# A change to a kernel

A Trainium2 kernel in raw Bass. Each change is traced through the code before it is run; then its result is given, and at the end why.

## The inputs

From the reference program:

~~~python
kernel_name = 'mk_prb_d2_jaxref_r8_7497d0'
~~~

The reference program's inputs, by name, type and shape:

~~~text
L0_attn_x: float32 [1, 2048, 128]
L0_attn_wq: float32 [1024, 128]
L0_attn_w_kv_down: float32 [64, 128]
L0_attn_w_k_up: float32 [1024, 64]
L0_attn_w_v_up: float32 [1024, 64]
L0_attn_wo: float32 [128, 1024]
L0_ffn_weight: float32 [128, 128]
L0_ffn_ln_gamma: float32 [128]
L0_ffn_ln_beta: float32 [128]
L1_attn_q_weight: float32 [128, 16, 8]
L1_attn_v_weight: float32 [128, 16, 8]
L1_attn_out_w: float32 [128, 128]
L1_attn_out_b: float32 [128]
L1_ffn_cn_w1: float32 [128, 128]
L1_ffn_cn_b1: float32 [128]
L1_ffn_cn_w2: float32 [128, 64]
L1_ffn_cn_b2: float32 [64]
L1_ffn_cn_w3: float32 [64, 32]
L1_ffn_cn_b3: float32 [32]
L1_ffn_cn_w4: float32 [32, 1]
L1_ffn_cn_b4: float32 [1]
L1_ffn_gc_w1: float32 [128, 64]
L1_ffn_gc_b1: float32 [64]
L1_ffn_gc_w2: float32 [64, 32]
L1_ffn_gc_b2: float32 [32]
L1_ffn_gc_w3: float32 [32, 1]
L1_ffn_gc_b3: float32 [1]
L1_ffn_adaptive_range: float32 [1]
~~~

## The kernel

This version passes the check below. Parts that the changes do not touch are left out, as marked.

~~~python
from contextlib import ExitStack
import concourse.bass as bass
from concourse import mybir
F32 = mybir.dt.float32
BF16 = mybir.dt.bfloat16
F16 = mybir.dt.float16
I32 = mybir.dt.int32
ALU = mybir.AluOpType
ACT = mybir.ActivationFunctionType
AX = mybir.AxisListType
P = 128
S = 2048
D = 128
H = 16
HD = 64
L = 64
PAIRS = H // 2
CH = 512
NCH = S // CH
NT = S // P
UNITS = sum((4 * c + 4) // 2 for c in range(NCH))
LAG = 3
WORK_BANKS, FIRST_WORK_BANKS = 4, 3
# ... lines 24 to 30 stand in the diff
LCOLS = 2 * L + 2
LOW = L + 2
TWIST_SIGNS = (1.0, -1.0, -1.0, 1.0)
NEG = -1.0e30
# ... lines 35 to 40 left out
PIECES = [(t, k, min(CH, (t + 1) * P - k)) for t in range(NT) for k in range(0, (t + 1) * P, CH)]
MAXES = len(PIECES)
PER_SLOT = 2
AHEAD = 13
ROPES = 2 * NCH
TURN_LAG, OUT_LAG = 2, 4
SLOTS = 2 * UNITS
TOTAL = PAIRS * SLOTS
# ... lines 49 to 58 stand in the diff
Z_MAX_AT, Z_SCALE_AT, Z_CLIP_AT = (64, 66, 68, 70), (104, 106, 108, 110), (105, 107, 109, 111)
# ... lines 60 to 63 left out
def rope_of_slot(w, lag):
    ahead, at = divmod(w - lag, SLOTS)
# ... lines 66 to 71 left out
    first, second = [], []
# ... lines 73 to 77 left out
    for swapped in range(2):
# ... lines 79 to 104 left out
for _places in WORKS:
    for _kind, _a, _e, _ in _places[0] + _places[1]:
        if _kind == "out":
            FFN_ADDED[_e // 2 * NCH + _a + 1] = _seen
# ... lines 109 to 115 stand in the diff
            return ctx.enter_context(nc.sbuf_tensor(name, shape, dt))
        def ps(name, shape):
            return ctx.enter_context(nc.psum_tensor(name, shape, F32))
        def sem(name):
            return ctx.enter_context(nc.semaphore(name))
        ST = ps("ST", [P, 2, CH])
        WK = ps("WK", [P, WORK_BANKS, CH])
        OO = ps("OO", [P, 2, CH])
        OU, RS = OO[:, 0, :], OO[:, 1, :]
        X = sb("X", [P, NT, D])
        XN = sb("XN", [P, NT, D])
        ACC = sb("ACC", [P, NT, D])
        XNT = sb("XNT", [P, S])
        XH = sb("XH", [P, S], F16)
        XL = sb("XL", [P, S], F16)
        LT = sb("LT", [P, S], F16)
# ... lines 132 to 141 stand in the diff
        CO = sb("CO", [P, cols.shape[1]])
        RW = sb("RW", [P, D])
        QS = sb("QS", [P, 2, S], F16)
        QM = sb("QM", [HD + 1, 2, S], F16)
        KK = sb("KK", [P, 2, S], F16)
        KL = sb("KL", [HD + 1, 2, S], F16)
        SG = sb("SG", [P, 4, S], F16)
        PR = sb("PR", [P, PBUF, 2, CH])
        PL = sb("PL", [P, PBUF, 2, CH], F16)
        ON = sb("ON", [P, NT, 2, L])
        OTH = sb("OTH", [P, 2, CH], F16)
        OTL = sb("OTL", [P, 2, CH], F16)
# ... lines 154 to 156 left out
        MT = sb("MT", [4, 2, P], F16)
        ST6 = sb("ST6", [P, NT, 6])
        MV = sb("MV", [P, NT, 2])
# ... lines 160 to 179 stand in the diff
        WM = sb("WM", [P, CH])
        EPSC = sb("EPSC", [P, 2])
        WT = sb("WT", [P, 2 * D])
        M1 = sb("M1", [P, 2, D])
        RAW = PR[:, :, :, :].rearrange("p b j n -> p (b j n)")
        WQ = RAW[:, 0:WCOLS]
        WKU = RAW[:, WCOLS:2 * WCOLS]
        WV = ON[0:HD, 0:H // 2, :, :].rearrange("p t j l -> p (t j) l")
        WO = PL[0:HD, :, :, :].bitcast(F32).rearrange("p b j n -> p (b j n)").rearrange("p (h m) -> p h m", h=H)
        Z = XN
        ZT = XNT
        RB = XN[:, :, :].rearrange("p (b t) d -> p b (t d)", b=RB_BUFS)
        RB0 = ACC[:, :, :].rearrange("p (b t) d -> p b (t d)", b=RB_BUFS)
# ... lines 193 to 197 left out
        TH = PL[:, :, :, :].bitcast(F32).rearrange("p b j n -> p b (j n)")
# ... lines 199 to 205 stand in the diff
        E4 = (ST[:, 0, :], ST[:, 1, :], LAST_BANKS[0], LAST_BANKS[2])
        NB = (OU, RS, LAST_BANKS[1], LAST_BANKS[3])
        PH = PR[:, :, :, :].bitcast(BF16).rearrange("p b j (n two) -> p b j n two", two=2)[:, :, :, :, 1]
        def mat(n, rows_=P, cols_=D):
            return MA[0:rows_, n * D:n * D + cols_]
# ... lines 211 to 217 stand in the diff
        pool = sem("pool_chain")
        var_ready, std_ready = sem("var_ready"), sem("std_ready")
        xn_ready, xnt_ready, xt_copied = sem("xn_ready"), sem("xnt_ready"), sem("xt_copied")
        split_ready, am_ready = sem("split_ready"), sem("am_ready")
        am_turned, dg_ready, am_spread = sem("am_turned"), sem("dg_ready"), sem("am_spread")
        score_scale = sem("score_scale")
        gg_copied, gg_peaks, z_peaks, ffn_added = sem("gg_copied"), sem("gg_peaks"), sem("z_peaks"), sem("ffn_added")
        rd_ready, var2_ready, std2_ready = sem("rd_ready"), sem("var2_ready"), sem("std2_ready")
        iv_ready, wd_scaled, wd_high = sem("iv_ready"), sem("wd_scaled"), sem("wd_high")
        wd_ready, w0_high, w0_ready = sem("wd_ready"), sem("w0_high"), sem("w0_ready")
        latt_ready, latt_high, latt_used = sem("latt_ready"), sem("latt_high"), sem("latt_used")
        lats_ready, lats_used = sem("lats_ready"), sem("lats_used")
        gg_ready, gg_scale, gg_high, gg_used = sem("gg_ready"), sem("gg_scale"), sem("gg_high"), sem("gg_used")
        w_scaled, w_high, w_low = sem("w_scaled"), sem("w_high"), sem("w_low")
        const_ready, kl_ready, mask_ready = sem("const_ready"), sem("kl_ready"), sem("mask_ready")
        rd2_ready, z_scaled = sem("rd2_ready"), sem("z_scaled")
        z_ready, zt_ready, zt_copied = sem("z_ready"), sem("zt_ready"), sem("zt_copied")
# ... lines 235 to 238 left out
        rope_product, rope_swapped = sem("rope_product"), sem("rope_swapped")
# ... lines 240 to 245 stand in the diff
        mt_copied, mrow_stacked = sem("mt_copied"), [sem("mrow_stacked0"), sem("mrow_stacked1")]
        scores_ready, probs_ready = sem("scores_ready"), sem("probs_ready")
# ... lines 248 to 258 left out
        s0_ready, biased = sem("s0_ready"), sem("biased")
# ... lines 260 to 265 stand in the diff
            return BANKS[n]
# ... lines 267 to 272 left out
        def bank_read(kind, a, e):
            if kind == "rope":
                return rope_product, e // 2 * (2 * ROPES) + a + 1
            if kind == "max":
                return piece_done, e * MAXES + a + 1
# ... lines 278 to 284 stand in the diff
                return ffn_added, a + 1
# ... lines 286 to 289 left out
        def _(sp):
            for c in range(NCH):
# ... lines 292 to 304 stand in the diff
            sp.dma_start(WO[:, :, :], woT.rearrange("(h d) m -> d h m", d=HD)).then_inc(g_in, 16)
            sp.dma_start(MA[:, EARLY_MATS * D:], mats[:, EARLY_MATS * D:]).then_inc(rest_in, 16)
            def stack(pair_, slot, half):
                cs, n = slice(half * 2 * CH, (half + 1) * 2 * CH), pair_ * ROPES + (half + 1) * NCH
# ... lines 309 to 354 stand in the diff
                mrow(2 * i, 3)
                mrow(2 * i + 1, 0)
                mrow(2 * i + 1, 1)
# ... lines 358 to 379 left out
            for c in range(NCH):
                sp.wait_ge(y_done, c + 1)
                sp.dma_start(out.rearrange("(t p) d -> p t d", p=P)[:, 4 * c:4 * c + 4, :],
                             X[:, 4 * c:4 * c + 4, :]).then_inc(stored, 16)
            sp.wait_ge(stored, 16 * NCH)
        @block.tensor
        def _(pe):
            def tile_T(src_tile, c, n, bank):
# ... lines 388 to 409 stand in the diff
                mm.then_inc(am_spread, 1)
            def latent(c):
                pe.wait_ge(wd_ready, 1)
                pe.wait_ge(split_ready, c + 1)
                cs = slice(c * CH, (c + 1) * CH)
                pe.matmul(LAT_BANKS[c], WDH[:, :], XH[:, cs], start=True, stop=False)
                pe.matmul(LAT_BANKS[c], WDH[:, :], XL[:, cs], start=False, stop=False)
# ... lines 417 to 422 stand in the diff
                                          IDH[:, :])
                    mm.then_inc(lats_ready, 1)
            def net(k, n):
                if k:
                    pe.wait_ge(m1_copied, k)
                lhs, rhs = ((mat(V1), mat(Q1)), (M1[:, 0, :], mat(WO1T)), (mat(Q1T), M1[:, 1, :]))[k]
# ... lines 429 to 435 stand in the diff
                                   start=True, stop=True, skip_group_check=True)
                mm.then_inc(gg_ready, 1)
            def ffn_transposes(c):
                pe.wait_ge(z_scaled, 4 * c + 4)
                pe.wait_ge(latt_used, min(c + 1, NCH - 1))
                if c == NCH - 1:
                    pe.wait_ge(zt_copied, 1)
# ... lines 443 to 445 left out
            def ffn(c, n):
                pe.wait_ge(wf_ready, 1)
                pe.wait_ge(z_ready, c + 1)
                for t in range(4):
                    mm = pe.matmul(WK[:, bank_of(n), t * P:(t + 1) * P],
                                   ZT[:, (4 * c + t) * P:(4 * c + t + 1) * P], WT[:, P:2 * P],
                                   start=True, stop=True, skip_group_check=True)
                mm.then_inc(ffn_ready, 1)
            def rope(kind, c, n, block_, swapped=0):
# ... lines 455 to 461 stand in the diff
                    pe.matmul(bank, w(WQH), XL[:, cs], start=False, stop=False)
                    mm = pe.matmul(bank, w(WQL), XH[:, cs], start=False, stop=True)
                else:
                    pe.matmul(bank, w(WKH), LT[:, cs], start=True, stop=False)
                    mm = pe.matmul(bank, w(WKL), LT[:, cs], start=False, stop=True)
                mm.then_inc(rope_ready, 1)
# ... lines 468 to 472 left out
            def mrow(c, n, e):
                if c:
                    pe.wait_ge(best_ready, e * (NCH - 1) + c)
                else:
                    pe.wait_ge(piece_done, e * MAXES + 4)
                pe.transpose(WK[0:4, bank_of(n), 0:P], NM[:, 4 * c:4 * c + 4] if c else MP[:, 0:4, 0], mat(IDENT))\
                    .then_inc(mrow_ready, 1)
# ... lines 480 to 620 left out
            for n, (kind, a) in enumerate(PROLOGUE):
                if n >= FIRST_WORK_BANKS:
                    was, b = PROLOGUE[n - FIRST_WORK_BANKS]
                    pe.wait_ge({"rope": rope_product, "max": piece_done, "mrow": mt_copied}[was], b + 1)
                if kind == "rope":
# ... lines 626 to 632 stand in the diff
                        pe.wait_ge(split_ready, c + 1)
# ... lines 634 to 660 stand in the diff
                        scores(g, 0)
# ... lines 662 to 666 left out
            pe.wait_ge(acc_ready, PAIRS * NCH)
# ... lines 668 to 699 left out
        def _(v):
            chain = [0]
            def link(ins):
                chain[0] += 1
                ins.then_inc(dve, 1)
                v.wait_ge(dve, chain[0])
# ... lines 706 to 729 left out
            v.tensor_tensor(RD2[:, :], RD2[:, :], RD[:, :], ALU.mult).then_inc(var2_ready, 1)
# ... lines 731 to 733 left out
            v.tensor_copy(IDB[:, :], mat(IDENT))
            v.tensor_copy(WM[:, CH - P:CH], mat(MASK_QK)).then_inc(mask_ready, 1)
            v.tensor_copy(MK[:, :], mat(MASK_KQ)).then_inc(const_ready, 1)
# ... lines 737 to 751 stand in the diff
                v.tensor_scalar(DG[0:n, k, 0:n], MA[0:n, 0:n], AMX[0:n, k:k + 1], None, ALU.mult).then_inc(dg_ready, 1)
            def powers_of_two(a, b):
                link(v.tensor_scalar(EX[:, a:b].bitcast(I32), AMG[:, a:b].bitcast(I32), 0x7F800000, None,
                                     ALU.bitwise_and))
                return v.reciprocal(IV[:, a:b], EX[:, a:b])
            maxima(0, 3, OU)
            v.wait_ge(am_spread, 1)
            link(v.tensor_scalar(AMG[:, 0:3], OU[:, P:P + 3], 1e-30, None, ALU.max))
# ... lines 760 to 776 stand in the diff
                v.tensor_tensor(LT[L:P, cs], LAT_BANKS[c][L:P, :], LT[L:P, cs], ALU.subtract).then_inc(latt_used, 1)
            def coupling(k, n):
                v.wait_ge(m1_ready, k + 1)
                if k == 0:
                    v.tensor_tensor(M1[:, 0, :], WK[:, bank_of(n), 0:D], mat(BLK), ALU.mult).then_inc(m1_copied, 1)
# ... lines 782 to 789 stand in the diff
                                apply_absolute_value=True).then_inc(gg_peaks, 1)
                if q:
# ... lines 792 to 798 stand in the diff
                link(v.tensor_scalar(SC[:, 6:7], IV[:, 4:5], 1.0, None, ALU.mult))
                v.sem_inc(gg_scale, 1)
            def gg_low(q):
                at = slice(q * CH, (q + 1) * CH)
# ... lines 803 to 805 left out
            def z_max(c):
                v.wait_ge(zt_copied, c + 1)
                v.tensor_reduce(ZM[:, c:c + 1], ZT[:, c * CH:(c + 1) * CH], AX.X, ALU.max,
                                apply_absolute_value=True).then_inc(z_peaks, 1)
                if c == NCH - 1:
                    v.tensor_reduce(AM[:, 5:6], mat(W_FFN), AX.X, ALU.add, apply_absolute_value=True).then_inc(z_peaks, 1)
# ... lines 812 to 818 stand in the diff
                v.tensor_scalar(SC[:, 2:3], SC[:, 2:3], QB, None, ALU.mult).then_inc(z_scale, 1)
                link(v.tensor_scalar(SC[:, 3:4], AMG[:, 5:6], 1.0 / (D * D), None, ALU.mult))
                v.tensor_scalar(SC[:, 5:6], AMG[:, 3:4], SC[:, 3:4], 1.0 / QB, ALU.mult, ALU.mult)
# ... lines 822 to 895 left out
            def works(uses):
                for kind, a, e, n in uses:
# ... lines 898 to 910 left out
                        turn_lows(a, n, chunk(e // 2, a) + 1)
# ... lines 912 to 918 stand in the diff
                        add_ffn(a, n)
                    elif kind == "net":
                        coupling(a, n)
            def stats(c):
                v.wait_ge(acc_ready, (PAIRS - 1) * NCH + c + 1)
                for t in range(4 * c, 4 * c + 4):
                    last = v.bn_stats(ST6[:, t, :], ACC[:, t, :])
# ... lines 926 to 960 left out
            for n, (kind, a) in enumerate(PROLOGUE):
                if kind == "rope":
# ... lines 963 to 968 stand in the diff
                    max_of(a, n, 0)
# ... lines 970 to 1024 left out
        def _(act):
            def standard(c):
                ts = slice(4 * c, 4 * c + 4)
                act.wait_ge(var_ready, c + 1)
                act.activation(SD[:, ts], MV[:, ts, 1], ACT.Sqrt, bias=EPSC[:, 0:1]).then_inc(std_ready, 1)
            def normalised(c):
                act.wait_ge(rd_ready, c + 1)
                for t in range(4 * c, 4 * c + 4):
                    act.activation(XN[:, t, :], X[:, t, :], ACT.Identity, bias=NR[:, t:t + 1], scale=RD[:, t:t + 1])\
# ... lines 1034 to 1046 stand in the diff
            standard(2)
            normalised(1)
            standard(3)
            transposed_copies(0)
# ... lines 1051 to 1066 stand in the diff
            def high(kind, c, k, pair_, rb=RB):
                act.wait_ge(rope_product, 2 * (pair_ * ROPES + k) + 2)
                act.activation(SG[:, 2 * kind, c * CH:(c + 1) * CH], rb[:, k % RB_BUFS, :], ACT.Copy).then_inc(high_ready, 1)
            def probs(g):
                c, k0 = UNIT[g % UNITS]
                act.wait_ge(unit_summed, g + 1)
                for j in range(2):
# ... lines 1074 to 1080 stand in the diff
            def x1_copy(c):
                act.wait_ge(x1t, c + 1)
                act.activation(XNT[:, c * CH:(c + 1) * CH], E4[c], ACT.Copy).then_inc(x1t_copied, 1)
            def turn_highs(c, n, done):
# ... lines 1085 to 1087 left out
                act.activation(OTH[:, c % 2, :], WK[:, bank_of(n), :], ACT.Copy).then_inc(turn_high, 1)
            def slot(w):
                if rope_of_slot(w, HIGH_LAG):
                    k, pair_ = rope_of_slot(w, HIGH_LAG)
# ... lines 1092 to 1100 stand in the diff
                        act.wait_ge(stacked[1][half], HALF_STACKED * pair_)
                        act.wait_ge(stacked_low[1][half], HALF_STACKED_LOW * pair_)
                    high(*ROPE_PARTS[k], k, pair_, RB0 if pair_ == 1 else RB)
# ... lines 1104 to 1124 left out
            def latent_copies():
                for g in range(2):
# ... lines 1127 to 1129 left out
                    act.activation(LS[:, 8 * g:8 * g + 8, LOW:LOW + L], tiles[:, :, L:P], ACT.Copy).then_inc(lats_used, 1)
            def ffn_copy(c):
# ... lines 1132 to 1139 stand in the diff
                if k == 0:
# ... lines 1141 to 1144 left out
                if k == 4:
                    act.wait_ge(rest_in, 48)
                    ffn_copy(0)
# ... lines 1148 to 1153 stand in the diff
            act.wait_ge(zt_ready, NCH)
            for q in range(2):
                act.wait_ge(gg_ready, q + 1)
# ... lines 1157 to 1163 stand in the diff
                slot(w)
            def gelu(dst, bank, bias, ready):
                act.activation(dst, bank, ACT.Gelu, bias=CO[:, bias:bias + 1]).then_inc(ready, 1)
# ... lines 1167 to 1195 left out
        def _(pool):
            pool.memset(KL[HD:HD + 1, :, :], MSHIFT).then_inc(kl_ready, 1)
            pool.wait_ge(kl_ready, 1)
            def low(kind, c, k, pair_, rb=RB):
                part, cs = 2 * kind, slice(c * CH, (c + 1) * CH)
# ... lines 1201 to 1214 stand in the diff
                for j in range(2):
                    n0 = max(0, k0 + j - 4 * c) * P
                    pool.wait_ge(probs_ready, 2 * g + j + 1)
                    pool.tensor_tensor(PL[:, b, j, n0:CH], PR[:, b, j, n0:CH], PH[:, b, j, n0:CH], ALU.subtract)\
                        .then_inc(low_probs, 1)
            def slot(w):
# ... lines 1221 to 1233 left out
def rotary():
    import numpy as np
# ... lines 1236 to 1242 stand in the diff
    from concourse import mybir as mb
# ... lines 1244 to 1250 stand in the diff
        full = np.zeros((P, D), np.float32)
# ... lines 1252 to 1269 left out
    cos, sin = rotary()
# ... lines 1271 to 1284 left out
~~~

## The check

Each version is built for the chip and then run in the instruction-level simulator with its race detector on. The run must end, and the outputs must be finite and agree with the reference within bounds. A version can fail by a data race, a semaphore race, a deadlock, NaN or inf, wrong values, a read of memory that it has not written, or a refusal by the build. The simulator fills memory that was never written with NaN and refuses most reads of bytes that still belong to an earlier tile.

## Change 1, to the kernel above

~~~diff
--- before.py
+++ after.py
@@ -24,7 +24,6 @@
 HIGH_LAG = 2
 WB = P + HD
 WCOLS = PAIRS * WB
-STACKS = tuple(tuple((j * (HD // 2), (2 * j + slot) * (HD // 2)) for j in range(2)) for slot in range(2))
 PBUF = 4
 RB_BUFS = 4
 MSHIFT = 2048.0
@@ -49,10 +48,11 @@
 FIRST_TRANSPOSES = TOTAL - 1 + TURN_LAG
 ROPE_SLOTS = (0, 3, 9, 13, 15, 19, 21, 23)
 ROPE_PARTS = ((0, 0), (0, 1), (1, 0), (1, 1), (0, 2), (0, 3), (1, 2), (1, 3))
-HALF_STACKED, HALF_STACKED_LOW = 128, 64
+HALF_STACKED, HALF_STACKED_LOW = 64, 32
 CHUNK_MAXED = {max(p for p, (t, _, _) in enumerate(PIECES) if t // 4 == c): c for c in range(NCH)}
 CHUNK_PIECE = {min(p for p, (t, _, _) in enumerate(PIECES) if t // 4 == c): c for c in range(NCH)}
-MODEL_AFTER = (2, 5)
+MODEL_AFTER = (13, 15)
+REST_MAX_AFTER, REST_TURN_AFTER, REST_SPREAD_AFTER = (3, 5), 6, 8
 ZT_AFTER = (9, 10, 11, 13)
 FIRST_TURNS = ((32, 34), (33, 35), (35, 37))
 GG_MAX_AT, GG_HIGH_AT, GG_LOW_AT = (24, 25), 30, (31, 32)
@@ -109,7 +109,7 @@
         _seen += _kind == "ffn"
 BANKS = [1 + n % FIRST_WORK_BANKS if n < len(PROLOGUE) else RING[(n - len(PROLOGUE)) % WORK_BANKS]
          for *_, n in ALL_WORKS]
-SCORES_AFTER = AHEAD * PER_SLOT - 5
+SCORES_AFTER = (12, 16, 20)
 def build(nc, x, wqT, wkT, wv, woT, mats, cols, rows, cosT, sinT, out):
     with ExitStack() as ctx:
         def sb(name, shape, dt=F32):
@@ -132,10 +132,10 @@
         LS = sb("LS", [P, NT, LCOLS], F16)
         COS = sb("COS", [P, S])
         SIN = sb("SIN", [P, S])
-        WQH = sb("WQH", [P, WCOLS], F16)
-        WQL = sb("WQL", [P, WCOLS], F16)
-        WKH = sb("WKH", [P, WCOLS], F16)
-        WKL = sb("WKL", [P, WCOLS], F16)
+        WQH = sb("WQH", [P, PAIRS * 2 * P], F16)
+        WQL = sb("WQL", [P, PAIRS * 2 * P], F16)
+        WKH = sb("WKH", [P, PAIRS * 2 * P], F16)
+        WKL = sb("WKL", [P, PAIRS * 2 * P], F16)
         GGH = sb("GGH", [P, PAIRS * D], F16)
         GGL = sb("GGL", [P, PAIRS * D], BF16)
         MA = sb("MA", [P, mats.shape[1]])
@@ -160,20 +160,21 @@
         SD = sb("SD", [P, NT])
         RD = sb("RD", [P, NT])
         RD2 = sb("RD2", [P, NT])
-        AM = sb("AM", [P, 6])
-        AMX = sb("AMX", [P, 3])
+        AM = sb("AM", [P, 8])
+        AMX = sb("AMX", [P, 4])
         GM = sb("GM", [P, 2])
         ZM = sb("ZM", [P, NCH])
-        DG = sb("DG", [3, 3, 3])
-        AMG = sb("AMG", [P, 6])
-        EX = sb("EX", [P, 6])
-        IV = sb("IV", [P, 6])
+        DG = sb("DG", [3, 4, 3])
+        AMG = sb("AMG", [P, 8])
+        EX = sb("EX", [P, 8])
+        IV = sb("IV", [P, 8])
         ONES = sb("ONES", [P, P])
         NR = sb("NR", [P, NT])
         WDH = sb("WDH", [P, P], F16)
         WDL = sb("WDL", [P, P], F16)
         IDH = sb("IDH", [P, P], F16)
         SC = sb("SC", [P, 8])
+        SX = sb("SX", [P, 4])
         TC = sb("TC", [P, 16])
         IDB = sb("IDB", [P, P], BF16)
         MK = sb("MK", [P, P], BF16)
@@ -199,7 +200,7 @@
         B4 = (ST[:, 0, :], ST[:, 1, :], WK[:, 0, :], WK[:, 3, :])
         LAT_BANKS = (ST[:, 0, :], ST[:, 1, :], WK[:, 0, :], RS)
         LATS_BANKS = tuple(bank.bitcast(F16) for bank in (OU, RS))
-        GG_BANKS = (OU, RS)
+        GG_BANKS = (ST[:, 1, :], WK[:, 0, :])
         ZT_BANKS = (ST[:, 0, :], ST[:, 1, :], WK[:, 0, :], ST[:, 0, :])
         G32 = XN[:, 0:PAIRS, :].rearrange("p t d -> p (t d)")
         LAST_BANKS = [WK[:, bank, :] for bank in BANKS[-4:]]
@@ -211,7 +212,7 @@
         (IDENT, WD2, MASK_QK, MASK_KQ, W_FFN, Q1, Q1T, V1, WO1T, BLK,
          CW1, CW2, CW3, CW4, GW1, GW2, GW3) = range(17)
         (C_B1, C_B2, C_B3, C_B4, G_B1, G_B2, G_B3, AR, SIGN, GAMMA, BETA) = range(11)
-        x_in, w_in = [sem(f"x_in{c}") for c in range(NCH)], [sem("wq_in"), sem("wk_in")]
+        x_in, w_in = [sem(f"x_in{c}") for c in range(NCH)], [sem("first_w_in"), sem("wq_in"), sem("wk_in")]
         m_in, rest_in = sem("m_in"), sem("rest_in")
         t_in, g_in = [sem("t_in0"), sem("t_in1")], sem("g_in")
         dve = sem("dve_chain")
@@ -240,6 +241,7 @@
         high_ready, low_ready = sem("high_ready"), sem("low_ready")
         first_stack, second_half = sem("first_stack"), sem("second_half")
         first_low = sem("first_low_stacked")
+        first_quarter = [sem("first_keys0_stacked"), sem("first_keys1_stacked")]
         stacked = [[sem(f"slot{slot}_half{half}_stacked") for half in range(2)] for slot in range(2)]
         stacked_low = [[sem(f"slot{slot}_half{half}_low_stacked") for half in range(2)] for slot in range(2)]
         piece_done, best_ready = sem("piece_done"), sem("best_ready")
@@ -260,6 +262,11 @@
         swapped_in, cn_out = [sem(f"swapped_in{c}") for c in range(NCH)], sem("cn_out")
         y_ready, y_done, stored = sem("y_ready"), sem("y_done"), sem("stored")
         block = ctx.enter_context(nc.Block())
+        def raw_rows(w, a, b, swapped):
+            return w[:, a * WB:b * WB].rearrange("p (r h c) -> p r h c", h=2, c=WB // 2)\
+                [:, :, :, swapped * (HD // 2):swapped * (HD // 2) + HD]
+        def rounded_rows(w, a, b, swapped):
+            return w[:, a * 2 * P:b * 2 * P].rearrange("p (r s h c) -> p r s h c", s=2, h=2, c=HD)[:, :, swapped, :, :]
         def first_block(w):
             return w[:, 0:WB]
         def bank_of(n):
@@ -278,7 +285,7 @@
             if kind == "mrow":
                 return mt_copied, chunk(e, a) + 1
             if kind == "peak":
-                return dg_ready, a + 2
+                return dg_ready, a + 3
             if kind == "spread":
                 return (gg_scale, 1) if a == 0 else (z_scale, 1)
             if kind == "ffn":
@@ -292,13 +299,16 @@
                 sp.dma_start(X[:, 4 * c:4 * c + 4, :], x.rearrange("(t p) d -> p t d", p=P)[:, 4 * c:4 * c + 4, :])\
                     .then_inc(x_in[c], 16)
             sp.dma_start(MA[:, 0:EARLY_MATS * D], mats[:, 0:EARLY_MATS * D]).then_inc(m_in, 16)
-            sp.dma_start(WQ[:, :], wqT).then_inc(w_in[0], 16)
+            sp.dma_start(first_block(WQ), first_block(wqT)).then_inc(w_in[0], 16)
             for half in range(2):
-                sp.dma_start(WKU[half * L:half * L + L, :], wkT).then_inc(w_in[1], 16)
+                sp.dma_start(first_block(WKU)[half * L:half * L + L, :], first_block(wkT)).then_inc(w_in[0], 16)
             for half in range(2):
                 cs = slice(half * 2 * CH, (half + 1) * 2 * CH)
                 sp.dma_start(COS[:, cs], cosT[:, cs]).then_inc(t_in[half], 16)
                 sp.dma_start(SIN[:, cs], sinT[:, cs]).then_inc(t_in[half], 16)
+            sp.dma_start(WQ[:, WB:], wqT[:, WB:]).then_inc(w_in[1], 16)
+            for half in range(2):
+                sp.dma_start(WKU[half * L:half * L + L, WB:], wkT[:, WB:]).then_inc(w_in[2], 16)
             sp.dma_start(CO[:, :], cols).then_inc(rest_in, 16)
             sp.dma_start(RW[:, :], rows).then_inc(rest_in, 16)
             sp.dma_start(WV[:, :, :], wv.rearrange("(h d) l -> d h l", d=HD)).then_inc(g_in, 16)
@@ -309,46 +319,36 @@
                 sp.wait_ge(high_ready, n)
                 if pair_:
                     sp.wait_ge(scores_ready, 2 * ((pair_ - 1) * SLOTS + (slot + 1) * UNITS))
-                for at, of in STACKS[slot]:
-                    sp.dma_start(QS[at:at + HD // 2, slot, cs], SG[of:of + HD // 2, 0, cs]).then_inc(stacked[slot][half], 16)
-                    for low in range(2):
-                        sp.dma_start(KK[HD * low + at:HD * low + at + HD // 2, slot, cs], SG[of:of + HD // 2, 2, cs])\
-                            .then_inc(stacked[slot][half], 16)
+                rows_ = slice(HD * slot, HD * slot + HD)
+                sp.dma_start(QS[0:HD, slot, cs], SG[rows_, 0, cs]).then_inc(stacked[slot][half], 16)
+                for low in range(2):
+                    sp.dma_start(KK[HD * low:HD * low + HD, slot, cs], SG[rows_, 2, cs]).then_inc(stacked[slot][half], 16)
                 sp.wait_ge(low_ready, n)
-                for at, of in STACKS[slot]:
-                    sp.dma_start(QS[HD + at:HD + at + HD // 2, slot, cs], SG[of:of + HD // 2, 1, cs])\
-                        .then_inc(stacked[slot][half], 16)
-                for at, of in STACKS[slot]:
-                    sp.dma_start(QM[at:at + HD // 2, slot, cs], SG[of:of + HD // 2, 0, cs]).then_inc(stacked_low[slot][half], 16)
-                    sp.dma_start(KL[at:at + HD // 2, slot, cs], SG[of:of + HD // 2, 3, cs]).then_inc(stacked_low[slot][half], 16)
+                sp.dma_start(QS[HD:P, slot, cs], SG[rows_, 1, cs]).then_inc(stacked[slot][half], 16)
+                sp.dma_start(QM[0:HD, slot, cs], SG[rows_, 0, cs]).then_inc(stacked_low[slot][half], 16)
+                sp.dma_start(KL[0:HD, slot, cs], SG[rows_, 3, cs]).then_inc(stacked_low[slot][half], 16)
             def mrow(e, c):
                 sp.wait_ge(mt_copied, chunk(e, c) + 1)
                 sp.dma_start(QM[HD:HD + 1, e % 2, c * CH:(c + 1) * CH], MT[:, c % 2, :]).then_inc(mrow_stacked[c % 2], 16)
-            def first_keys(half, ready):
-                cs = slice(half * 2 * CH, (half + 1) * 2 * CH)
-                for at, of in STACKS[0]:
-                    for low in range(2):
-                        sp.dma_start(KK[HD * low + at:HD * low + at + HD // 2, 0, cs], SG[of:of + HD // 2, 2, cs])\
-                            .then_inc(ready, 16)
+            def first_keys(cs, ready):
+                for low in range(2):
+                    sp.dma_start(KK[HD * low:HD * low + HD, 0, cs], SG[0:HD, 2, cs]).then_inc(ready, 16)
             sp.wait_ge(high_ready, NCH)
+            sp.dma_start(QS[0:HD, 0, :], SG[0:HD, 0, :]).then_inc(first_stack, 16)
             sp.wait_ge(low_ready, NCH)
-            for at, of in STACKS[0]:
-                for low in range(2):
-                    sp.dma_start(QS[HD * low + at:HD * low + at + HD // 2, 0, :], SG[of:of + HD // 2, low, :])\
-                        .then_inc(first_stack, 16)
-            for at, of in STACKS[0]:
-                sp.dma_start(QM[at:at + HD // 2, 0, :], SG[of:of + HD // 2, 0, :]).then_inc(first_low, 16)
-            sp.wait_ge(high_ready, NCH + 2)
-            first_keys(0, first_stack)
+            sp.dma_start(QS[HD:P, 0, :], SG[0:HD, 1, :]).then_inc(first_stack, 16)
+            for c in range(2):
+                sp.wait_ge(high_ready, NCH + c + 1)
+                first_keys(slice(c * CH, (c + 1) * CH), first_quarter[c])
+            sp.dma_start(QM[0:HD, 0, :], SG[0:HD, 0, :]).then_inc(first_low, 16)
             sp.wait_ge(high_ready, 2 * NCH)
-            first_keys(1, second_half)
+            first_keys(slice(2 * CH, S), second_half)
+            mrow(0, 0)
             sp.wait_ge(low_ready, 2 * NCH)
-            for at, of in STACKS[0]:
-                sp.dma_start(KL[at:at + HD // 2, 0, :], SG[of:of + HD // 2, 3, :]).then_inc(first_low, 16)
+            sp.dma_start(KL[0:HD, 0, :], SG[0:HD, 3, :]).then_inc(first_low, 16)
             stack(0, 1, 0)
+            mrow(0, 1)
             stack(0, 1, 1)
-            mrow(0, 0)
-            mrow(0, 1)
             mrow(0, 2)
             for i in range(PAIRS):
                 more = i + 1 < PAIRS
@@ -388,22 +388,30 @@
                 for t in range(4):
                     mm = pe.transpose(bank[:, t * P:(t + 1) * P], src_tile(4 * c + t), mat(IDENT))
                 mm.then_inc(n, 1)
+            def turn_maxima(k, columns, n):
+                pe.wait_ge(am_ready, k + 1)
+                if k:
+                    pe.wait_ge(iv_ready, k)
+                pe.transpose(OU[0:n, 0:P], columns, mat(IDENT)).then_inc(am_turned, 1)
+            def spread_maxima(k, n):
+                pe.wait_ge(dg_ready, k + 1)
+                pe.matmul(OU[:, P:P + n], ONES[0:n, :], DG[0:n, k, 0:n], start=True, stop=True,
+                          skip_group_check=True).then_inc(am_spread, 1)
             pe.wait_ge(m_in, 16)
             for c in range(NCH):
                 pe.wait_ge(xn_ready, 4 * c + 4)
                 tile_T(lambda t: XN[:, t, :], c, xnt_ready, B4[c])
-            pe.wait_ge(am_ready, 1)
-            pe.transpose(OU[0:3, 0:P], AM[:, 0:3], mat(IDENT)).then_inc(am_turned, 1)
-            pe.wait_ge(dg_ready, 1)
-            pe.matmul(OU[:, P:P + 3], ONES[0:3, :], DG[0:3, 0, 0:3], start=True, stop=True,
-                      skip_group_check=True).then_inc(am_spread, 1)
+                if c == 1:
+                    turn_maxima(0, AM[:, 0:3], 3)
+                if c == 2:
+                    spread_maxima(0, 3)
             def peak(k, n):
-                pe.wait_ge(am_ready, k + 2)
+                pe.wait_ge(am_ready, k + 3)
                 pe.transpose(WK[0:1, bank_of(n), 0:P], AM[:, 4 - k:5 - k], mat(IDENT)).then_inc(am_turned, 1)
             def spread(k, n):
                 bank = WK[:, bank_of(n), :]
-                pe.wait_ge(dg_ready, k + 2)
-                mm = pe.matmul(bank[:, 0:1], ONES[0:1, :], DG[0:1, k + 1, 0:1], start=True, stop=True,
+                pe.wait_ge(dg_ready, k + 3)
+                mm = pe.matmul(bank[:, 0:1], ONES[0:1, :], DG[0:1, k + 2, 0:1], start=True, stop=True,
                                skip_group_check=True)
                 if k:
                     mm = pe.matmul(bank[:, 1:2], ONES[:, :], AM[:, 5:6], start=True, stop=True, skip_group_check=True)
@@ -417,6 +425,7 @@
                 pe.matmul(LAT_BANKS[c], WDL[:, :], XH[:, cs], start=False, stop=True).then_inc(latt_ready, 1)
             def latent_by_token():
                 pe.wait_ge(latt_used, NCH)
+                pe.wait_ge(iv_ready, 2)
                 for g in range(2):
                     for t in range(8):
                         mm = pe.transpose(LATS_BANKS[g][:, t * P:(t + 1) * P], LT[:, (8 * g + t) * P:(8 * g + t + 1) * P],
@@ -429,7 +438,7 @@
                 pe.matmul(WK[:, bank_of(n), 0:D], lhs, rhs, start=True, stop=True).then_inc(m1_ready, 1)
             def latent_to_model(half):
                 pe.wait_ge(g_in, 32)
-                pe.wait_ge(lats_used, half + 1)
+                pe.wait_ge(zt_copied, half + 2)
                 for h in range(8 * half, 8 * half + 8):
                     q0, n = h % 2 * L, h // 2
                     mm = pe.matmul(GG_BANKS[half][q0:q0 + L, n % 4 * D:(n % 4 + 1) * D], WV[:, h, :], WO[:, h, :],
@@ -455,7 +464,7 @@
                 bank = WK[:, bank_of(n), :]
                 cs = slice(c * CH, (c + 1) * CH)
                 def w(t):
-                    at = block_ * WB + swapped * HD
+                    at = (2 * block_ + swapped) * P
                     return t[:, at:at + P]
                 if kind == 0:
                     pe.matmul(bank, w(WQH), XH[:, cs], start=True, stop=False)
@@ -626,7 +635,7 @@
                     kind_, c = divmod(a // 2, NCH)
                     pe.wait_ge(w0_ready, kind_ + 1)
                     if bank_of(n) == 3:
-                        pe.wait_ge(xt_copied, NCH)
+                        pe.wait_ge(split_ready, NCH)
                     if kind_:
                         pe.wait_ge(latt_used, c + 1)
                     else:
@@ -634,27 +643,34 @@
                     rope(kind_, c, n, 0, a % 2)
                     if not kind_ and a % 2:
                         latent(c)
+                    if a == REST_TURN_AFTER:
+                        turn_maxima(1, AM[:, 6:8], 2)
+                    if a == REST_SPREAD_AFTER:
+                        spread_maxima(1, 2)
                     if a in ZT_AFTER:
                         ffn_transposes(ZT_AFTER.index(a))
                     if a == 2 * ROPES - 5:
                         latent_by_token()
+                    if a in MODEL_AFTER:
+                        latent_to_model(MODEL_AFTER.index(a))
                 elif kind == "max":
                     if a == 0:
-                        pe.wait_ge(first_stack, 128)
+                        pe.wait_ge(first_stack, 32)
+                        pe.wait_ge(first_quarter[0], 32)
+                    if PIECES[a][0] == 4 and PIECES[a][1] == 0:
+                        pe.wait_ge(first_quarter[1], 32)
                     if PIECES[a][0] == 8 and PIECES[a][1] == 0:
-                        pe.wait_ge(second_half, 64)
+                        pe.wait_ge(second_half, 32)
                     max_piece(a, n, 0)
-                    if a in MODEL_AFTER:
-                        latent_to_model(MODEL_AFTER.index(a))
-                    if a == SCORES_AFTER:
+                    if a == SCORES_AFTER[0]:
                         pe.wait_ge(gg_copied, 2)
                         pe.wait_ge(zt_copied, NCH)
                         pe.wait_ge(lats_used, 2)
                         pe.sem_inc(unit_summed, PBUF)
-                        pe.wait_ge(first_low, 64)
+                        pe.wait_ge(first_low, 32)
                         pe.wait_ge(kl_ready, 1)
-                    if SCORES_AFTER <= a < SCORES_AFTER + LAG:
-                        g = a - SCORES_AFTER
+                    if a in SCORES_AFTER:
+                        g = SCORES_AFTER.index(a)
                         c, k0 = UNIT[g]
                         if k0 == 0:
                             pe.wait_ge(mrow_stacked[c % 2], 16)
@@ -737,15 +753,20 @@
             def split(c):
                 cs = slice(c * CH, (c + 1) * CH)
                 v.wait_ge(xt_copied, c + 1)
-                v.tensor_tensor(XL[:, cs], XNT[:, cs], XH[:, cs], ALU.subtract).then_inc(split_ready, 1)
+                v.tensor_tensor(XL[:, cs], B4[c], XH[:, cs], ALU.subtract).then_inc(split_ready, 1)
+            v.wait_ge(w_in[0], 48)
+            v.tensor_reduce(AM[:, 0:1], first_block(WQ), AX.X, ALU.max, apply_absolute_value=True)
+            v.tensor_reduce(AM[:, 2:3], first_block(WKU), AX.X, ALU.max, apply_absolute_value=True).then_inc(am_ready, 1)
             split(0)
-            v.wait_ge(w_in[0], 16)
-            v.tensor_reduce(AM[:, 0:1], WQ[:, :], AX.X, ALU.max, apply_absolute_value=True)
-            v.wait_ge(w_in[1], 32)
-            v.tensor_reduce(AM[:, 2:3], WKU[:, :], AX.X, ALU.max, apply_absolute_value=True).then_inc(am_ready, 1)
-            split(1)
-            v.wait_ge(std2_ready, 1)
-            v.reciprocal(RD2[:, :], SD[:, :]).then_inc(rd2_ready, 1)
+            def rest_max(k):
+                v.wait_ge(w_in[k + 1], 16 + 16 * k)
+                last = v.tensor_reduce(AM[:, 6 + k:7 + k], (WQ, WKU)[k][:, WB:], AX.X, ALU.max, apply_absolute_value=True)
+                if k:
+                    last.then_inc(am_ready, 1)
+            def rest_scales():
+                v.wait_ge(am_spread, 2)
+                link(v.tensor_scalar(AMG[:, 6:8], OU[:, P:P + 2], 1e-30, None, ALU.max))
+                powers_of_two(6, 8).then_inc(iv_ready, 1)
             def maxima(k, n, bank):
                 v.wait_ge(am_turned, k + 1)
                 link(v.tensor_reduce(AMX[0:n, k:k + 1], bank[0:n, 0:P], AX.X, ALU.max))
@@ -760,17 +781,23 @@
             powers_of_two(0, 3).then_inc(iv_ready, 1)
             v.wait_ge(iv_ready, 1)
             v.tensor_scalar(WT[:, 0:P], mat(WD2), IV[:, 1:2], None, ALU.mult).then_inc(wd_scaled, 1)
-            split(2)
+            split(1)
             def first_low(k):
                 raw, hi, lo = ((WQ, WQH, WQL), (WKU, WKH, WKL))[k]
                 v.wait_ge(w0_high, k + 1)
-                v.scalar_tensor_tensor(out=first_block(lo), in0=first_block(raw), scalar=IV[:, 2 * k:2 * k + 1],
-                                       in1=first_block(hi), op0=ALU.mult, op1=ALU.subtract).then_inc(w0_ready, 1)
+                for s in range(2):
+                    last = v.scalar_tensor_tensor(out=rounded_rows(lo, 0, 1, s), in0=raw_rows(raw, 0, 1, s),
+                                                  scalar=IV[:, 2 * k:2 * k + 1], in1=rounded_rows(hi, 0, 1, s),
+                                                  op0=ALU.mult, op1=ALU.subtract)
+                last.then_inc(w0_ready, 1)
             first_low(0)
             v.wait_ge(wd_high, 1)
             v.tensor_tensor(WDL[:, :], WT[:, 0:P], WDH[:, :], ALU.subtract).then_inc(wd_ready, 1)
+            split(2)
+            first_low(1)
+            v.wait_ge(std2_ready, 1)
+            v.reciprocal(RD2[:, :], SD[:, :]).then_inc(rd2_ready, 1)
             split(3)
-            first_low(1)
             def latent_low(c):
                 cs = slice(c * CH, (c + 1) * CH)
                 v.wait_ge(latt_high, c + 1)
@@ -782,8 +809,10 @@
                 else:
                     v.tensor_copy(M1[:, 2 - k, :], WK[:, bank_of(n), 0:D]).then_inc(m1_copied, 1)
             def score_scales():
-                link(v.tensor_scalar(SC[:, 1:2], EX[:, 0:1], EX[:, 1:2], HD ** -0.5, ALU.mult, ALU.mult))
-                v.tensor_scalar(SC[:, 0:1], SC[:, 1:2], EX[:, 2:3], None, ALU.mult).then_inc(score_scale, 1)
+                for k, (q, kk) in enumerate(((0, 2), (6, 7))):
+                    link(v.tensor_scalar(SX[:, 2 + k:3 + k], EX[:, q:q + 1], EX[:, 1:2], HD ** -0.5, ALU.mult, ALU.mult))
+                    v.tensor_scalar(SX[:, k:k + 1], SX[:, 2 + k:3 + k], EX[:, kk:kk + 1], None, ALU.mult)\
+                        .then_inc(score_scale, 1)
             def gg_max(q):
                 v.wait_ge(gg_copied, q + 1)
                 v.tensor_reduce(GM[:, q:q + 1], G32[:, q * CH:(q + 1) * CH], AX.X, ALU.max,
@@ -792,7 +821,7 @@
                     v.wait_ge(gg_peaks, 2)
                     v.tensor_reduce(AM[:, 4:5], GM[:, :], AX.X, ALU.max).then_inc(am_ready, 1)
             def gg_scales(n):
-                v.wait_ge(am_spread, 2)
+                v.wait_ge(am_spread, 3)
                 link(v.tensor_scalar(AMG[:, 4:5], WK[:, bank_of(n), 0:1], 1e-30, None, ALU.max))
                 link(powers_of_two(4, 5))
                 v.tensor_scalar(SC[:, 7:8], EX[:, 1:2], EX[:, 4:5], None, ALU.mult)
@@ -812,7 +841,7 @@
                     v.wait_ge(z_peaks, NCH + 1)
                     v.tensor_reduce(AM[:, 3:4], ZM[:, :], AX.X, ALU.max).then_inc(am_ready, 1)
             def z_scales(n):
-                v.wait_ge(am_spread, 3)
+                v.wait_ge(am_spread, 4)
                 v.tensor_scalar(AMG[:, 5:6], WK[:, bank_of(n), 1:2], 1e-30, None, ALU.max)
                 link(v.tensor_scalar(AMG[:, 3:4], WK[:, bank_of(n), 0:1], 1e-30, None, ALU.max))
                 link(v.reciprocal(SC[:, 2:3], AMG[:, 3:4]))
@@ -912,7 +941,7 @@
                     elif kind == "out":
                         add_out(a, n, chunk(e // 2, a) + 1)
                     elif kind == "peak":
-                        maxima(a + 1, 1, WK[:, bank_of(n), :])
+                        maxima(a + 2, 1, WK[:, bank_of(n), :])
                     elif kind == "spread":
                         (gg_scales, z_scales)[a](n)
                     elif kind == "ffn":
@@ -963,6 +992,12 @@
                     rotate(a // 2 % NCH, a // 2, 0, a % 2, bank_of(n), RB0)
                     if a % 2 and 0 <= a // 2 - 1 < NCH:
                         latent_low(a // 2 - 1)
+                    if a in REST_MAX_AFTER:
+                        rest_max(REST_MAX_AFTER.index(a))
+                    if a == REST_TURN_AFTER:
+                        maxima(1, 2, OU)
+                    if a == REST_SPREAD_AFTER:
+                        rest_scales()
                 elif kind == "max":
                     if a == 0:
                         v.wait_ge(mask_ready, 1)
@@ -1034,13 +1069,22 @@
                         .then_inc(xn_ready, 1)
             def transposed_copies(c):
                 act.wait_ge(xnt_ready, c + 1)
-                act.activation(XNT[:, c * CH:(c + 1) * CH], B4[c], ACT.Copy)
                 act.activation(XH[:, c * CH:(c + 1) * CH], B4[c], ACT.Copy).then_inc(xt_copied, 1)
             def ffn_normalised(a, b):
                 act.wait_ge(rd2_ready, 1)
                 act.wait_ge(xnt_ready, NCH)
                 for t in range(a, b):
                     act.activation(Z[:, t, :], XN[:, t, :], ACT.Copy, scale=RD2[:, t:t + 1]).then_inc(z_scaled, 1)
+            def first_weights():
+                act.wait_ge(iv_ready, 1)
+                for s in range(2):
+                    last = act.activation(rounded_rows(WQH, 0, 1, s), raw_rows(WQ, 0, 1, s), ACT.Copy, scale=IV[:, 0:1])
+                last.then_inc(w0_high, 1)
+                act.wait_ge(wd_scaled, 1)
+                act.activation(WDH[:, :], WT[:, 0:P], ACT.Copy).then_inc(wd_high, 1)
+                for s in range(2):
+                    last = act.activation(rounded_rows(WKH, 0, 1, s), raw_rows(WKU, 0, 1, s), ACT.Copy, scale=IV[:, 2:3])
+                last.then_inc(w0_high, 1)
             standard(0)
             standard(1)
             normalised(0)
@@ -1051,16 +1095,12 @@
             normalised(2)
             transposed_copies(1)
             normalised(3)
+            first_weights()
+            transposed_copies(2)
             act.wait_ge(var2_ready, 1)
             act.wait_ge(rd_ready, NCH)
             act.activation(SD[:, :], RD2[:, :], ACT.Sqrt, bias=EPSC[:, 1:2]).then_inc(std2_ready, 1)
-            transposed_copies(2)
             transposed_copies(3)
-            act.wait_ge(iv_ready, 1)
-            act.activation(first_block(WQH), first_block(WQ), ACT.Copy, scale=IV[:, 0:1]).then_inc(w0_high, 1)
-            act.wait_ge(wd_scaled, 1)
-            act.activation(WDH[:, :], WT[:, 0:P], ACT.Copy).then_inc(wd_high, 1)
-            act.activation(first_block(WKH), first_block(WKU), ACT.Copy, scale=IV[:, 2:3]).then_inc(w0_high, 1)
             def latent_high(c):
                 act.wait_ge(latt_ready, c + 1)
                 act.activation(LT[:, c * CH:(c + 1) * CH], LAT_BANKS[c], ACT.Copy).then_inc(latt_high, 1)
@@ -1074,7 +1114,7 @@
                     n0 = max(0, k0 + j - 4 * c) * P
                     act.wait_ge(scores_ready, 2 * g + j + 1)
                     act.activation(PR[:, g % PBUF, j, n0:CH], ST[:, scores_bank(g, j), n0:CH], ACT.Exp,
-                                   scale=SC[:, 0:1]).then_inc(probs_ready, 1)
+                                   scale=SX[:, min(g // (2 * UNITS), 1):min(g // (2 * UNITS), 1) + 1]).then_inc(probs_ready, 1)
             def x1_standard(a, b, chunks):
                 act.wait_ge(x1_stats, chunks)
                 act.activation(SD[:, a:b], MV[:, a:b, 1], ACT.Sqrt, bias=EPSC[:, 0:1]).then_inc(x1_std, 1)
@@ -1092,9 +1132,11 @@
                     half = k // NCH
                     if k % NCH == 0:
                         if pair_ == 1:
-                            act.wait_ge(first_stack, 128)
-                            act.wait_ge(second_half, 64)
-                            act.wait_ge(first_low, 64)
+                            act.wait_ge(first_stack, 32)
+                            for quarter in first_quarter:
+                                act.wait_ge(quarter, 32)
+                            act.wait_ge(second_half, 32)
+                            act.wait_ge(first_low, 32)
                         else:
                             act.wait_ge(stacked[0][half], HALF_STACKED * (pair_ - 1))
                             act.wait_ge(stacked_low[0][half], HALF_STACKED_LOW * (pair_ - 1))
@@ -1132,8 +1174,13 @@
                 act.wait_ge(zt_ready, c + 1)
                 act.activation(ZT[:, c * CH:(c + 1) * CH], ZT_BANKS[c], ACT.Identity, bias=CO[:, BETA:BETA + 1],
                                scale=CO[:, GAMMA:GAMMA + 1]).then_inc(zt_copied, 1)
-            for k, (raw, hi) in enumerate(((WQ, WQH), (WKU, WKH))):
-                act.activation(hi[:, WB:WCOLS], raw[:, WB:WCOLS], ACT.Copy, scale=IV[:, 2 * k:2 * k + 1]).then_inc(w_high, 1)
+            def rest_weights():
+                act.wait_ge(iv_ready, 2)
+                for k, (raw, hi) in enumerate(((WQ, WQH), (WKU, WKH))):
+                    for s in range(2):
+                        last = act.activation(rounded_rows(hi, 1, PAIRS, s), raw_rows(raw, 1, PAIRS, s), ACT.Copy,
+                                              scale=IV[:, 6 + k:7 + k])
+                    last.then_inc(w_high, 1)
             for k in range(2 * NCH):
                 if k < NCH:
                     latent_high(k)
@@ -1148,6 +1195,7 @@
                     ffn_copy(1)
                 if k == 5:
                     ffn_copy(2)
+                    rest_weights()
                     latent_copies()
                 if k == 6:
                     ffn_copy(3)
@@ -1157,7 +1205,7 @@
                 act.activation(G32[:, q * CH:(q + 1) * CH], GG_BANKS[q], ACT.Copy).then_inc(gg_copied, 1)
             act.activation(TC[:, 15:16], EPSC[:, 0:1], ACT.Exp)
             act.wait_ge(w_low, 2)
-            act.wait_ge(score_scale, 1)
+            act.wait_ge(score_scale, 2)
             for g in range(LAG):
                 probs(g)
             for w in range(TOTAL + OUT_LAG):
@@ -1201,14 +1249,20 @@
                 pool.wait_ge(high_ready, pair_ * ROPES + k + 1)
                 pool.tensor_tensor(SG[:, part + 1, cs], rb[:, k % RB_BUFS, :], SG[:, part, cs], ALU.subtract)\
                     .then_inc(low_ready, 1)
-            for k, (raw, hi, lo) in enumerate(((WQ, WQH, WQL), (WKU, WKH, WKL))):
+            def rest_low(k):
+                raw, hi, lo = ((WQ, WQH, WQL), (WKU, WKH, WKL))[k]
                 pool.wait_ge(w_high, k + 1)
-                pool.tensor_scalar(raw[:, WB:WCOLS], raw[:, WB:WCOLS], IV[:, 2 * k:2 * k + 1], None, ALU.mult)\
+                pool.tensor_scalar(raw[:, WB:WCOLS], raw[:, WB:WCOLS], IV[:, 6 + k:7 + k], None, ALU.mult)\
                     .then_inc(w_scaled, 1)
                 pool.wait_ge(w_scaled, k + 1)
-                pool.tensor_tensor(lo[:, WB:WCOLS], raw[:, WB:WCOLS], hi[:, WB:WCOLS], ALU.subtract).then_inc(w_low, 1)
-                for c in range(NCH):
-                    low(k, c, k * NCH + c, 0, RB0)
+                for s in range(2):
+                    last = pool.tensor_tensor(rounded_rows(lo, 1, PAIRS, s), raw_rows(raw, 1, PAIRS, s),
+                                              rounded_rows(hi, 1, PAIRS, s), ALU.subtract)
+                last.then_inc(w_low, 1)
+            for k in range(ROPES):
+                low(*divmod(k, NCH), k, 0, RB0)
+            rest_low(0)
+            rest_low(1)
             def low_of(g):
                 c, k0 = UNIT[g % UNITS]
                 b = g % PBUF
@@ -1236,7 +1290,7 @@
     inv = (1.0 / np.float32(10000.0) ** (np.arange(0, HD, 2, dtype=np.float32) / np.float32(HD))).astype(np.float32)
     ang = (np.arange(S, dtype=np.float32)[None, :] * inv[:, None]).astype(np.float64)
     cos, sin = np.cos(ang).astype(np.float32), np.sin(ang).astype(np.float32)
-    return np.concatenate([cos] * 4), np.concatenate([-sin, -sin, sin, sin])
+    return np.concatenate([cos] * 4), np.concatenate([-sin, sin, -sin, sin])
 def kernel(**inputs):
     import numpy as np
     import concourse.bacc as bacc
@@ -1244,7 +1298,7 @@
     from concourse.bass_utils import run_bass_kernel_spmd as run
     g = {k: np.asarray(v) for k, v in inputs.items()}
     def interleaved(w):
-        first, second = (w.reshape(PAIRS, 2, 2, HD // 2, -1)[:, :, j].reshape(PAIRS, HD, -1) for j in range(2))
+        first, second = (w.reshape(H, 2, HD // 2, -1)[:, j] for j in range(2))
         return np.concatenate([first, second, first], 1).reshape(WCOLS, -1).T
     def wide(a):
         a = a if a.ndim == 2 else a[None, :]
~~~

### Trace

1. Hunks in order.
   - STACKS is dropped. HALF_STACKED becomes 64/32, MODEL_AFTER (13, 15), SCORES_AFTER (12, 16, 20).
   - WQH/WQL/WKH/WKL grow to 2048 F16 columns. AM, AMX, DG, AMG, EX and IV widen; SX is new.
   - GG_BANKS moves from OU/RS to ST1/WK0.
   - w_in becomes three semaphores; first_quarter is new; raw_rows and rounded_rows are new.
   - SP: split weight loads, whole-head stacking, mrow(0,0) and mrow(0,1) earlier.
   - PE: maxima turned between tile transposes, a second maxima round in OU, new waits.
   - DVE: `split` reads B4; rest_max and rest_scales are new; am/dg/spread counts shift by one.
   - ACT: XNT copy removed, weight rounding reordered. Pool: low ropes before rest_low.
   - Host: weight interleaving and sine signs.

2. Layout. The host makes `[first, second, first]` per head: 96 columns, 16 heads, 1536 = WCOLS. raw_rows takes columns 0..63 (f, s) of each 96 for swapped=0 and 32..95 (s, f) for swapped=1. rounded_rows gives block r, copy s, two heads of 64. For rows 1..7 both sides are [P,7,2,64]; for block 0, [P,1,2,64]. `at = (2 * block_ + swapped) * P` reads block 0 at 0 and 128, and block 7 swapped at 1920..2047, which is the end. Sine `[-sin, sin, -sin, sin]` gives f·cos − s·sin on f rows and s·cos + f·sin on s rows. SG rows 64·slot..+63 are then one head in f, s order, so `rows_ = slice(HD * slot, HD * slot + HD)` fits.

3. Space. Four weights grow 1024 bytes each, 4096 in all, plus under 100 bytes. The printed large buffers come to roughly 185 KiB against about 208 KiB, so the growth is not near the limit.

4. Is B4 overwritten before `split` reads it? `v.wait_ge(xt_copied, c + 1)` puts DVE after the ACT read, so one engine reads the bank at a time. latent(c) rewrites ST0, ST1, WK0 only after split_ready c+1. WK3 is first taken by rope n=2, which waits `split_ready, NCH`. The Trainium skill's PSUM page says different engines must be kept apart by bank and quadrant; these waits do that. XNT then has ffn_copy as its first writer, under the name ZT.

5. Does the startup chain cycle? DVE: maxima into AM, split(0), maxima(0), iv_ready 1, wd_scaled, split(1), first_low(0), WDL, split(2), first_low(1), reciprocal, split(3). PE turns the maxima after tile_T(1) and spreads after tile_T(2), needing xn_ready 12. ACT issues normalised(2) and normalised(3) before first_weights waits on iv_ready. first_weights then needs only wd_scaled, issued before split(1). ACT copies chunk 2, makes std2, then chunk 3; DVE asks in that same order. No cycle.

6. Second maxima round. rest_max(0) follows DVE rope a=3, rest_max(1) follows a=5 and lifts am_ready to 2. PE after a=6 waits am_ready 2 and iv_ready 1, the latter meaning DVE has finished with OU from round 0. DVE after a=6 runs maxima(1, 2, OU) on am_turned 2 and posts dg_ready 2. PE after a=8 spreads; DVE after a=8 waits am_spread 2, then posts iv_ready 2. PE's a=7 and a=8 ropes need rope_product 5 and 6 only. latent_by_token rewrites OU after `iv_ready, 2`, and RS after latt_used 4. Ordered on both sides.

7. Later counts. gg gives am_ready 3, z gives 4; peak waits k+3. DG planes are k+2 = 2, 3 of 4, AMX likewise. am_turned is 3, 4 through maxima(a+2); gg_scales waits am_spread 3, z_scales 4; the bank wait is dg_ready a+3. All agree.

8. GG in ST1 and WK0. After a=13 half 0 waits zt_copied 2: ffn_copy(1) has drained ST1. After a=15 half 1 waits zt_copied 3: WK0 is drained. ACT provides these at k=4 and k=5, before it asks for gg_ready. Its iv_ready 2 wait at k=5 comes from DVE a=8. Prologue works use banks 1..3. The first scores wait `gg_copied, 2` before ST is touched, and WK0's later users follow on PE.

9. Stacking. first_stack receives two DMAs, 32; each first_quarter 32; second_half 32; first_low QM+KL 32. Per half, stacked receives QS, two KK, QS low: 64; the low one 32. All waits demand full totals, as the DMA page of the Trainium skill requires. Pieces t<4 read keys below 512 (quarter 0), t=4..7 add quarter 1, and a=12 (t=8) waits second_half.

10. Could SP and PE block each other? SP waits mt_copied 1 before the KL load, and PE after a=12 waits first_low 32. Chunk 0 ends at piece 3, chunk 1 at piece 11. mt_copied 1 must come from an mrow work placed before that point; the order inside PROLOGUE is built in omitted lines. The printed counts leave eight pieces of slack for chunk 0 and eight for chunk 1's unit at a=20. mrow(0,1) delays only stack(0,1,1), which prologue maxima of slot 0 do not read.

11. Pool and PR. Ropes 0..7 come first, so DVE's reuse of RB0 at k=4 is freed by low(0). rest_low scales raw in place after w_high, hence after ACT's read, which itself follows iv_ready 2 and DVE's maxima. Exp overwrites PR only after w_low 2.

12. Score scale: SX0 uses EX 0, 1, 2 for pair 0, SX1 uses EX 6, 1, 7 later; `min(g // (2 * UNITS), 1)` switches at the pair boundary. ACT waits score_scale 2. Where score_scales is called lies in omitted lines; it must follow rest_scales.

13. Weighing. No printed count or bank order fails. The riskiest new access is latent_to_model writing ST1 and WK0, closed by `pe.wait_ge(zt_copied, half + 2)`. The residual risks are the omitted placements of mrow works and of score_scales. The forecast is that the check should succeed.

Verdict before the run: it passes the check (chance of passing: 77 in 100).

### Result

The version passed the check.

## Why change 1 passed

A near version failed with a data race:

~~~text
PsumBankConflict: PSUM bank conflict (core 0): PE WRITE(OO) and the earlier DVE READ(OO) both use PSUM bank 6, partitions 0-31, and nothing orders them: the earlier instruction is DVE instruction #96 and engine PE is only synchronized with DVE instructions through #94.
Prior Instruction I-13171 : DVE TensorScalarPtr wait:S[am_spread]>=2 out=[dt.float32@AMG_set+6:[[8, 128], [1, 2]]] in=[dt.float32@OO_set+128:[[1024, 128], [1, 2]], 0.000000000000000000000000000001] op0=AluOpType.max reverse0=False op1=AluOpType.bypass reverse1=False apply_transpose=False is_tensor_scalar_addr=False is_scalar_tensor_tensor=False is_tensor_tensor_scan=False negate_second_output=False  update:S[dve_chain]++1
[cut]
~~~

From that version to this one:

~~~diff
--- before.py
+++ after.py
@@ -53,5 +53,5 @@
 CHUNK_PIECE = {min(p for p, (t, _, _) in enumerate(PIECES) if t // 4 == c): c for c in range(NCH)}
 MODEL_AFTER = (13, 15)
-REST_MAX_AFTER, REST_TURN_AFTER, REST_SPREAD_AFTER = (3, 5), 8, 10
+REST_MAX_AFTER, REST_TURN_AFTER, REST_SPREAD_AFTER = (3, 5), 6, 8
 ZT_AFTER = (9, 10, 11, 13)
 FIRST_TURNS = ((32, 34), (33, 35), (35, 37))
@@ -391,4 +391,6 @@
             def turn_maxima(k, columns, n):
                 pe.wait_ge(am_ready, k + 1)
+                if k:
+                    pe.wait_ge(iv_ready, k)
                 pe.transpose(OU[0:n, 0:P], columns, mat(IDENT)).then_inc(am_turned, 1)
             def spread_maxima(k, n):
@@ -424,4 +426,5 @@
             def latent_by_token():
                 pe.wait_ge(latt_used, NCH)
+                pe.wait_ge(iv_ready, 2)
                 for g in range(2):
                     for t in range(8):
~~~

The place most easily broken is OU, which is PSUM bank 6 when ST, WK and OO are counted in order. Round two of the weight maxima uses it, and `latent_by_token` then overwrites it at `a == 2 * ROPES - 5`, that is a=11.

In the near version the spread came at a=10, so `rest_scales` read OU after DVE's a=10 work. The message names that read: DVE #96, waiting `am_spread` >= 2 and writing `AMG_set+6`. The conflicting PE write is likely the first transposes of `latent_by_token`. Its wait `latt_used, NCH` is met by `latent_low(3)` at a=9, before that read, so PE was synchronized only through #94.

The passing version closes this twice. `REST_SPREAD_AFTER` is 8, so the read precedes `latent_low(3)` on DVE, and `link` waits for the read to complete. `pe.wait_ge(iv_ready, 2)` also waits for `powers_of_two(6, 8)`, which follows the read. By the code either alone would order the pair; neither alone was run.

The rule is that two engines' accesses to one PSUM bank and quadrant must be ordered. The message states it for bank 6, partitions 0-31, and the Trainium skill's PSUM page states it for the chip. The simulator pass proves nothing about the chip.

The trace in hindsight. The forecast was right. Step 6 decided it: it puts the OU rewrite "after `iv_ready, 2`". Step 13 instead ranked `latent_to_model` as riskiest, where the near run points to `latent_by_token`.

Step 6 is false in "need rope_product 5 and 6 only": a=7 also waits w0_ready 1 and split_ready 4, and a=8, whose bank is 3, waits w0_ready 2, split_ready 4 and latt_used 1; DVE posts all of these by a=3, so no cycle follows. Step 10 is false in "delays only stack(0,1,1)": on SP it also holds back `mrow(0, 2)` and the `for i in range(PAIRS)` loop.

Steps 10 and 12 rested on left-out lines, the places of the mrow works and of the `score_scales` call. The pass settles both doubts for the simulator.

To carry over. When a PSUM bank gets an extra round of use before its next writer, check that the writer's wait is met by an increment that shows the last read of that round complete, such as one on that read or on a later compute instruction of its engine, not by one posted earlier.
